# A change to a kernel

A Trainium2 kernel in Tile. Each change is traced through the code before it is run; then its result is given, and at the end why.

## The inputs

From the reference program:

~~~python
kernel_name = 'mk_seq_postln_d1_jaxref_r4_a0e41a'
_drawn_inputs = setup_inputs
def setup_inputs(seed: int=0):
    np.random.seed(seed)
    _w = jnp.asarray
    def _L0_attn_setup():
        import jax, jax.numpy as jnp
        import numpy as np
        D_MODEL, D_STATE, D_CONV, EXPAND = (256, 16, 4, 2)
        D_INNER = EXPAND * D_MODEL
        BATCH, SEQ = (2, 1024)
        key = jax.random.key(seed)
        ks = jax.random.split(key, 6)
        s = 0.02
        return {'input_tensor': jax.random.normal(ks[0], (BATCH, SEQ, D_MODEL), jnp.float32), 'W_in': jax.random.normal(ks[1], (D_MODEL, 2 * D_INNER), jnp.float32) * s, 'conv_w': jax.random.normal(ks[2], (D_INNER, 1, D_CONV), jnp.float32) * s, 'conv_b': jnp.zeros((D_INNER,), jnp.float32), 'W_x': jax.random.normal(ks[3], (D_INNER, 2 * D_STATE + 1), jnp.float32) * s, 'A_log': jnp.log(jnp.arange(1, D_STATE + 1, dtype=jnp.float32)), 'D_param': jnp.ones((D_INNER,), jnp.float32), 'W_out': jax.random.normal(ks[4], (D_INNER, D_MODEL), jnp.float32) * s}
    _L0_attn_in = _L0_attn_setup()
    def _L0_ffn_setup():
        import jax, jax.numpy as jnp
        import numpy as np
        D_MODEL, D_FF, N_EXP = (256, 1024, 8)
        key = jax.random.key(seed)
        ks = jax.random.split(key, 8)
        s = lambda fan_in: 1.0 / np.sqrt(fan_in)
        x = jax.random.normal(ks[0], (4, 512, D_MODEL), dtype=jnp.float32)
        Wr = jax.random.uniform(ks[1], (N_EXP, D_MODEL), jnp.float32, -s(D_MODEL), s(D_MODEL))
        br = jax.random.uniform(ks[2], (N_EXP,), jnp.float32, -s(D_MODEL), s(D_MODEL))
        W1 = jax.random.uniform(ks[3], (N_EXP, D_FF, D_MODEL), jnp.float32, -s(D_MODEL), s(D_MODEL))
        b1 = jax.random.uniform(ks[4], (N_EXP, D_FF), jnp.float32, -s(D_MODEL), s(D_MODEL))
        W2 = jax.random.uniform(ks[5], (N_EXP, D_MODEL, D_FF), jnp.float32, -s(D_FF), s(D_FF))
        b2 = jax.random.uniform(ks[6], (N_EXP, D_MODEL), jnp.float32, -s(D_FF), s(D_FF))
        return {'x': x, 'Wr': Wr, 'br': br, 'W1': W1, 'b1': b1, 'W2': W2, 'b2': b2}
    _L0_ffn_in = _L0_ffn_setup()
    _d = {'L0_attn_input_tensor': _L0_attn_in['input_tensor'], 'L0_attn_W_in': _L0_attn_in['W_in'], 'L0_attn_conv_w': _L0_attn_in['conv_w'], 'L0_attn_conv_b': _L0_attn_in['conv_b'], 'L0_attn_W_x': _L0_attn_in['W_x'], 'L0_attn_A_log': _L0_attn_in['A_log'], 'L0_attn_D_param': _L0_attn_in['D_param'], 'L0_attn_W_out': _L0_attn_in['W_out'], 'L0_ffn_Wr': _L0_ffn_in['Wr'], 'L0_ffn_br': _L0_ffn_in['br'], 'L0_ffn_W1': _L0_ffn_in['W1'], 'L0_ffn_b1': _L0_ffn_in['b1'], 'L0_ffn_W2': _L0_ffn_in['W2'], 'L0_ffn_b2': _L0_ffn_in['b2']}
    _x0 = _d['L0_attn_input_tensor']
    _d['L0_attn_input_tensor'] = jax.random.normal(jax.random.fold_in(jax.random.key(seed), 1), (1, 4096, 256), dtype=_x0.dtype)
    del _x0
    return _d
def setup_inputs(seed=0):
    import zlib
    import numpy as np
    out = dict(_drawn_inputs(seed))
    spreads = {'L0_attn_conv_b': (0.0, 0.354), 'L0_attn_D_param': (1.0, 0.6)}
    factors = {'L0_attn_W_in': 3.15,
     'L0_attn_conv_w': 8.0,
     'L0_attn_W_x': 8.0,
     'L0_attn_A_log': 8.0,
     'L0_attn_W_out': 2.937,
     'L0_ffn_b1': 4.035,
     'L0_ffn_b2': 3.17}
    for name, (base, spread) in spreads.items():
        noise = np.random.default_rng([zlib.crc32(name.encode()), seed]).standard_normal(out[name].shape)
        drawn = base * np.exp(spread * noise) if base else spread * noise
        out[name] = jnp.asarray(drawn.astype(out[name].dtype))
    for name, factor in factors.items():
        out[name] = (out[name] * factor).astype(out[name].dtype)
    return out
~~~

## The kernel

This version passes the check below. Parts that the changes do not touch are left out, as marked.

~~~python
from contextlib import ExitStack
import concourse.bass as bass
import concourse.tile as tile
from concourse import mybir
from concourse._compat import with_exitstack
from concourse.masks import make_identity
F32 = mybir.dt.float32
I32 = mybir.dt.int32
BF16 = mybir.dt.bfloat16
AF = mybir.ActivationFunctionType
ALU = mybir.AluOpType
AX = mybir.AxisListType
PSUM = bass.MemoryType.PSUM
DRAM = bass.MemoryType.DRAM
P = 128
T, D = 4096, 256
DI, NS, KC = 512, 16, 4
NE, FF = 8, 1024
TB = 512
NB = T // TB
JT = TB // P
NT = T // P
DC = D // P
CC = DI // P
FC = FF // P
NSB = (T + NE * (P - 1)) // P
EARLY = {n: -(-(n * TB - NE * (P - 1)) // P) for n in (3, 5, 6)}
SURE = 32
WARM = 12
AHEAD = 2
SLOTS = 3
RUN = -(-(SURE - EARLY[6]) // SLOTS)
ROOM = (8, 8, 8, 48, 48)
EXTRA, LESS, MORE = len(ROOM), min(ROOM), max(ROOM)
LONG = {EARLY[6] + SLOTS * n: n for n in range(EXTRA)}
assert EXTRA <= RUN and sorted(ROOM) == list(ROOM)
SELDOM = SURE - 4
EPS = 1e-5
Q, H = 32, 64
OFF = 2 * NE * T
XW = 2 * NS + 1
NM = NE + 1
LROWS = NE * T // P + 1
O2 = DC * FF
OB = O2 + FC * D
OC = OB + FC
WROW = OC + D
RD, RB, RC = 0, 32, 64
NR = RC + NS
ROUND = """
    project.0:0 gauge:1 gate:2 project.1:0 tokens_of:4 taps.0:0 gauge_out:1 taps.1:0
    project.2:0 project.3:0 taps.2:0 project_out.0:2 taps.3:0 rank:3 project_out.1:2
    project_out.2:2 blocks_of:3 look_weights:0 project.4:0 project.5:0 look_out:1
    project.6:0 scan:1 project_out.3:2 choose:2 look:0 project.7:0
"""
ROUNDS = 12
QUARTERS = {
    7: "030001202020010100010001000",
    8: "001000000010110110000000021",
    9: "100001011000101000000001001",
    10: "000000000000110000110000222",
    11: "000100000000000000000000000",
}
LOG_SERIES = (0.33333338, 0.19999444, 0.14308298, 0.1071537, 0.1214478)
@with_exitstack
# ... lines 66 to 82 left out
):
    nc = tc.nc
    ctx.enter_context(tc.manual_schedule(engines={mybir.EngineType.PE}))
    const = ctx.enter_context(tc.tile_pool(name="const", bufs=1))
    dram = ctx.enter_context(tc.tile_pool(name="dram", bufs=1, space=DRAM))
    ps = ctx.enter_context(tc.tile_pool(name="ps", bufs=3, space=PSUM))
    a2 = ctx.enter_context(tc.tile_pool(name="a2", bufs=2))
    a3 = ctx.enter_context(tc.tile_pool(name="a3", bufs=3))
    def bank(tag, name, bufs=None):
        return ps.tile([P, 512], F32, tag=tag, name=name, bufs=bufs)
    x1d = dram.tile([T + 1, D], F32, name="x1d")
    lists = dram.tile([LROWS * P, 1], I32, name="lists")
    st = {}
    def load(i):
        xTb = a2.tile([P, DC, TB], F32, tag="xTb", name=f"xTb{i}")
        at = slice(i * TB, (i + 1) * TB)
        if i:
            nc.sync.dma_start(xTb, xT[:, at].rearrange("(c p) t -> p c t", p=P))
        xb = a2.tile([P, JT, D + NM], F32, tag="xb", name=f"xb{i}")
        st[i] = {"xTb": xTb, "xb": xb}
    def load_rows(i):
        nc.sync.dma_start(
            st[i]["xb"][:, :, 0:D], x[i * TB : (i + 1) * TB, :].rearrange("(j p) d -> p j d", p=P)
        )
    load(0)
    win = const.tile([P, DC, 2 * DI], F32, name="win")
    first = TB // 2
    def columns(at):
        nc.sync.dma_start(win[:, :, at], W_in[:, at].rearrange("(c p) n -> p c n", p=P))
    for at in (slice(0, first), slice(first, TB)):
# ... lines 113 to 118 left out
    cw = const.tile([P, CC, KC], F32, name="cw")
    nc.scalar.dma_start(cw, conv_w.rearrange("(c p) k -> p c k", p=P))
    cb = const.tile([P, CC], F32, name="cb")
    nc.scalar.dma_start(cb, conv_b)
    columns(slice(DI, 2 * DI))
    wr = const.tile([P, DC, Q], F32, name="wr")
# ... lines 125 to 127 left out
    wx = const.tile([P, CC, H], F32, name="wx")
    nc.vector.memset(wx, 0.0)
    al = const.tile([NS, 1], F32, name="al")
    dp = const.tile([P, CC], F32, name="dp")
    wout = const.tile([P, CC, D + NM], F32, name="wout")
    brb = const.tile([P, NE], F32, name="brb")
    nega = const.tile([NS, 1], F32, name="nega")
    def load_later():
        nc.sync.dma_start(wx[:, :, 0:XW], W_x.rearrange("(c p) n -> p c n", p=P))
        nc.sync.dma_start(al, A_log)
        nc.sync.dma_start(dp, D_param)
        nc.sync.dma_start(woutT, W_outT.rearrange("(c p) n -> p c n", p=P))
        nc.sync.dma_start(wout[:, :, 0:D], W_out.rearrange("(c p) d -> p c d", p=P))
        nc.sync.dma_start(brb, br.to_broadcast([P, NE]))
        nc.sync.dma_start(x1d[T : T + 1, :], parts_[P - 1 : P, 0:D])
        nc.sync.dma_start(lists.rearrange("(p n) one -> p (n one)", p=P), noone)
    eps = const.tile([P, 1], F32, name="eps")
    nc.gpsimd.memset(eps, EPS)
    ident = const.tile([P, P], F32, name="ident")
    make_identity(nc, ident)
    ones = const.tile([P, P], F32, name="ones")
    nc.gpsimd.memset(ones, 1.0)
    idle = bank("tr", "idle", 2)
    for n in range(WARM):
        nc.tensor.transpose(idle[:, n % 4 * P : (n % 4 + 1) * P], ident, ident)
    def iota(shape, pattern, base, channel, name, dtype=F32):
        t = const.tile(shape, dtype, name=name)
        nc.gpsimd.iota(
            t, pattern=pattern, base=base, channel_multiplier=channel,
            allow_small_or_imprecise_dtypes=True,
        )
        return t
    back = iota([P, NE], [[-1, NE]], NE, 0, "back")
    part = iota([P, 1], [[0, 1]], 0, 1, "part")
    blockno = iota([P, NSB], [[P, NSB]], 0, 0, "blockno")
    blockoff = iota([P, NSB], [[P, NSB]], OFF, 0, "blockoff")
    tokenno = iota([P, NT], [[P, NT]], 0, 1, "tokenno", I32)
    noone = iota([P, LROWS], [[0, LROWS]], T, 0, "noone", I32)
    oneb = const.tile([P, P], BF16, name="oneb")
    nc.vector.tensor_copy(oneb, ones)
    trib = const.tile([P, P], BF16, name="trib")
    nc.gpsimd.affine_select(
        trib, oneb, pattern=[[1, P]], compare_op=ALU.is_gt, fill=0.0, base=0,
        channel_multiplier=-1,
    )
    sr = const.tile([P, JT, NR], F32, name="sr")
    nc.gpsimd.memset(sr, 0.0)
    parts_ = const.tile([P, TB], F32, name="parts_")
    nc.gpsimd.memset(parts_, 0.0)
    ones8 = const.tile([P, NE], F32, name="ones8")
    nc.gpsimd.memset(ones8, 1.0)
    earlier = const.tile([P, NB + 1, NE], BF16, name="earlier")
# ... lines 180 to 183 left out
    def layernorm(pool, rows, done, name):
        n = rows.shape[0]
        st = pool.tile([P, 6], F32, tag="st", name=f"st{name}")[0:n, :]
        nc.vector.bn_stats(st, rows)
        mv = pool.tile([P, 2], F32, tag="mv", name=f"mv{name}")[0:n, :]
        nc.vector.bn_aggr(mv, st)
        sd = pool.tile([P, 1], F32, tag="sd", name=f"sd{name}")[0:n, :]
        nc.scalar.activation(sd, mv[:, 1:2], AF.Sqrt, bias=eps[0:n, :])
        nc.vector.reciprocal(sd, sd)
        nc.vector.tensor_scalar(done, rows, mv[:, 0:1], sd, ALU.subtract, ALU.mult)
    index, weights, further = {}, {}, {}
    taken = iota([P, NE], [[T, NE]], 0, 0, "taken")
    held = []
    spare = const.tile([1, NSB - SURE], I32, name="spare")
    expertno = iota([P, NE], [[1, NE]], 0, 0, "expertno")
    r1 = ctx.enter_context(tc.tile_pool(name="r1", bufs=1))
    def order(b0, b):
        if b0 == EARLY[6] and b < SURE - b0:
            b = b % SLOTS * RUN + b // SLOTS
        return slice(b, b + 1)
    def table(b0, nb, columns, rows, early):
        def small(tag, shape, dtype=F32):
            return r1.tile([P, *shape], dtype, tag=tag, name=f"{tag}{b0}")
        def wide(a, n=nb):
            return a.unsqueeze(1).to_broadcast([P, n, NE])
        def number(n):
            return blockno[:, 0:n].unsqueeze(2).to_broadcast([P, n, NE])
        pn = bank("tr", f"pn{b0}", 2)
        nc.tensor.matmul(
            pn[:, 0:NE], lhsT=oneb, rhs=earlier[:, columns, :], start=True, stop=True
        )
        up = small("up", [NE], I32)
        nc.vector.tensor_scalar(
            up, pn[:, 0:NE], 0.0 if early else float(P - 1), None, ALU.add
        )
        nc.vector.tensor_scalar(up, up, -P, None, ALU.bitwise_and)
        whole = small("whole", [NE])
        nc.vector.tensor_tensor(whole, up, taken, ALU.subtract)
        longer = 0 if early else EXTRA
        if longer:
            def down(tag, rows):
                t = small(tag, [NE], I32)
                nc.vector.tensor_scalar(t, pn[:, 0:NE], float(P - 1 - rows), None, ALU.add)
                nc.vector.tensor_scalar(t, t, -P, None, ALU.bitwise_and)
                return t
# ... lines 229 to 272 left out
            )
            used = small("used", [longer])
            nc.vector.tensor_reduce(used, mine, AX.X, ALU.add)
            nc.vector.scalar_tensor_tensor(
                blockno[:, 0:longer], used, -float(OFF), blockno[:, 0:longer], ALU.mult, ALU.add
            )
            nc.vector.tensor_scalar(key, low, -float(P + OFF), None, ALU.add)
            nc.vector.tensor_tensor(key, key, at, ALU.subtract)
            nc.vector.tensor_tensor(mine, mine, wide(key, longer), ALU.mult)
            row_of = small("row_of", [longer])
            nc.vector.tensor_reduce(row_of, mine, AX.X, ALU.add)
        ends = small("ends", [NE])
        nc.vector.tensor_tensor_scan(ends, ones8, whole, 0.0, ALU.mult, ALU.add)
        starts = small("starts", [NE])
        nc.vector.tensor_tensor(starts, ends, whole, ALU.subtract)
        if not early:
            total = const.tile([1, 1], I32, name="total")
# ... lines 290 to 294 left out
        if longer:
            nc.vector.tensor_scalar(shift, shift, base[:, 2:3], None, ALU.subtract)
        past = small("past", [nb, NE])
        nc.vector.tensor_tensor(past, wide(ends), number(nb), ALU.is_le)
        here = small("here", [nb, NE])
        nc.vector.tensor_tensor(here, wide(starts), number(nb), ALU.is_le)
        nc.vector.tensor_tensor(here, here, past, ALU.subtract)
        nc.vector.tensor_tensor(here, here, wide(shift), ALU.mult)
        row = small("row", [nb + longer])
        nc.vector.tensor_reduce(row[:, 0:nb], here, AX.X, ALU.add)
        if longer:
            nc.vector.tensor_tensor(row[:, 0:longer], row[:, 0:longer], row_of, ALU.add)
            nc.vector.tensor_scalar(
                row[:, longer:nb], row[:, longer:nb], base[:, 0:1], None, ALU.subtract
            )
            nc.vector.scalar_tensor_tensor(
                row[:, nb:], row_of, float(P), blockoff[:, 0:longer], ALU.add, ALU.add
            )
        nc.vector.tensor_tensor(row[:, 0:nb], row[:, 0:nb], blockoff[:, 0:nb], ALU.add)
        n = nb + longer
        own = small("own", [n])[0:n, :]
        nc.vector.tensor_tensor(own, row[0:n, :], ident[0:n, 0:n], ALU.mult)
        line = small("line", [1])[0:n, :]
        nc.vector.tensor_reduce(line, own, AX.X, ALU.add)
        lineno = small("lineno", [1], I32)[0:n, :]
        nc.vector.tensor_scalar(lineno, line, 1.0 / P, float(LROWS - 1), ALU.mult, ALU.min)
        entries = small("entries", [P], I32)[0:n, :]
        nc.gpsimd.indirect_dma_start(
            out=entries, out_offset=None,
            in_=lists.rearrange("(r c) one -> r (c one)", c=P),
            in_offset=bass.IndirectOffsetOnAxis(ap=lineno, axis=0),
        )
        eb = small("eb", [nb])
        nc.vector.tensor_reduce(eb, past, AX.X, ALU.add)
        if longer:
            nc.vector.tensor_tensor(eb[:, 0:longer], eb[:, 0:longer], expert_of, ALU.add)
        nc.vector.tensor_scalar(eb, eb, float(P), None, ALU.mult)
        if not early:
            nc.vector.tensor_scalar(
                spare, eb[0:1, SURE - b0 : NSB - b0], float((NE - 1) * P), None, ALU.min
# ... lines 335 to 340 left out
        widx = const.tile([P, nb], I32, name=f"widx{b0}")
        nc.vector.tensor_scalar(widx, eb, part, None, ALU.add)
        for b in range(min(nb, SURE - b0)):
            weights[b0 + b] = widx[:, order(b0, b)]
        if early:
            left = small("left", [NE])
            nc.vector.tensor_scalar(left, starts, -1.0, float(nb * P), ALU.mult, ALU.add)
            nc.vector.scalar_tensor_tensor(left, left, 0.0, whole, ALU.max, ALU.min)
            nc.vector.tensor_tensor(taken, taken, left, ALU.add)
        def lookup():
            pi = bank("tr", f"pi{b0}", 2)
            numbers = small("numbers", [P])[0:n, :]
            nc.vector.tensor_copy(numbers, entries)
            nc.tensor.transpose(pi[:, 0:n], numbers, ident[0:n, 0:n])
            tidx = const.tile([P, n], I32, name=f"tidx{b0}")
            nc.vector.tensor_copy(tidx, pi[:, 0:n])
            for b in range(nb):
                index[b0 + b] = rows, tidx[:, order(b0, b)]
            for b, x in LONG.items() if longer else ():
                further[b] = tidx[:, nb + x : nb + x + 1]
        return lookup
    m2 = ctx.enter_context(tc.tile_pool(name="m2", bufs=2))
    m3 = ctx.enter_context(tc.tile_pool(name="m3", bufs=3))
    held_weights = [const.tile([P, WROW], F32, name=f"we{n}") for n in range(SLOTS)]
    woutT = held_weights[-1][:, 0 : DC * DI].rearrange("p (c n) -> p c n", c=DC)
    def router_weights():
        pw = bank("tr", "pw", 2)
        for dc in range(DC):
            nc.tensor.matmul(
                pw[:, 0:NE], lhsT=ones, rhs=wr[:, dc, 0:NE], start=(dc == 0), stop=(dc == DC - 1)
            )
        mean = const.tile([P, NE], F32, name="mean")
        nc.vector.tensor_scalar(mean, pw[:, 0:NE], 1.0 / D, None, ALU.mult)
        nc.vector.tensor_tensor(
            wr[:, :, 0:NE], wr[:, :, 0:NE], mean.unsqueeze(1).to_broadcast([P, DC, NE]),
            ALU.subtract,
        )
    xgs, wes, turned, hid, last, open_, ys = {}, {}, {}, {}, {}, {}, {}
    xgf, openf, yf, ends_, wide_, xss, seldom_in = {}, {}, {}, {}, {}, {}, []
    current = 0
    def gather(to, rows, at):
        nc.gpsimd.indirect_dma_start(
            out=to, out_offset=None, in_=x1d[0:rows, :],
            in_offset=bass.IndirectOffsetOnAxis(ap=at, axis=0),
        )
    def prefetch(b):
        for n in range(b, min(b + AHEAD, SURE - 1) + 1):
            if n in index and n not in xgs:
                xgs[n] = m3.tile([P, D], F32, tag="xg", name=f"xg{n}", bufs=4)
                gather(xgs[n], *index[n])
                if n in LONG:
                    ends_[n] = a2.tile([P, CC, KC - 1 + TB], F32, tag="xc", name=f"long{n}")
                    ends_[n] = ends_[n].rearrange("p c t -> p (c t)")
                    gather(ends_[n][:, 0:D], index[n][0], further[n])
                    xgf[n] = ends_[n][:, 0:D]
            if n in weights and n not in wes:
                wes[n] = held_weights[n % SLOTS]
                nc.gpsimd.indirect_dma_start(
                    out=wes[n][:, :], out_offset=None, in_=experts,
                    in_offset=bass.IndirectOffsetOnAxis(ap=weights[n], axis=0),
                    bounds_check=NE * P - 1, oob_is_err=False,
                )
    def more_of(b):
        return ROOM[LONG[b]] if b in LONG else 0
    def tile_of(b):
        return Q if more_of(b) <= Q else H
    def buffer(b):
        if b not in wide_:
            wide_[b] = a3.tile([P, CC, TB], F32, tag="sg", name=f"wide{b}")
            wide_[b] = wide_[b].rearrange("p c t -> p (c t)")
        return wide_[b]
    def seldom_rows():
        if not seldom_in:
            rows = a3.tile([P, CC, TB], F32, tag="cv", name="seldom")
            seldom_in.append(rows.rearrange("p c t -> p (c t)"))
        return seldom_in[0]
    def turn(b):
        n = P + more_of(b)
        px = bank("tr", f"pg{b}", 2)
        for dc in range(DC):
            at = slice(dc * P, (dc + 1) * P)
            nc.tensor.transpose(px[:, at], xgs[b][:, at], ident)
            if b in LONG:
                nc.tensor.transpose(px[:, D + dc * P : D + (dc + 1) * P], xgf[b][:, at], ident)
        if b in LONG:
            turned[b] = buffer(b)[:, FC * n : (FC + DC) * n]
        elif b >= SURE:
            turned[b] = seldom_rows()[:, (NSB - SURE) * D :][:, 0 : DC * P]
        else:
            turned[b] = m2.tile([P, DC * P], F32, tag="xgT", name=f"xgT{b}")
        for at, rows in ((0, P), (P, n - P)):
            if rows:
                first = DC * at
                nc.vector.tensor_copy(
                    turned[b].rearrange("p (c t) -> p c t", t=n)[:, :, at : at + rows],
                    px[:, first : first + D].rearrange("p (c t) -> p c t", t=P)[:, :, 0:rows],
                )
    def hidden(b, half):
        we, xgT, w = wes[b], turned[b], P + more_of(b)
        if half == 0:
            if b in LONG:
                hid[b] = buffer(b)[:, 0 : FC * w].rearrange("p (c t) -> p c t", t=w)
            else:
                hid[b] = m2.tile([P, FC, P], F32, tag="hT", name=f"hT{b}")
        hT = hid[b]
        per = 512 // P if b not in LONG else 2
# ... lines 447 to 465 left out
    def close(b, half):
        we, hT = wes[b], hid[b]
        if half == 0:
            open_[b] = bank("o", f"pe{b}")
        py = open_[b]
        def out_weights(fc):
            return we[:, O2 + fc * D : O2 + (fc + 1) * D]
# ... lines 473 to 479 left out
        if b in LONG:
            openf[b], n, w = bank("o", f"pf{b}"), more_of(b), tile_of(b)
            for fc in range(FC):
                g = fc * w % P
                nc.tensor.matmul(
                    openf[b][g : g + n, 0:D], lhsT=hT[:, fc, P:], rhs=out_weights(fc),
                    start=(fc < P // w), stop=(fc >= FC - P // w), tile_position=(0, g),
                )
        xss[b] = m2.tile([P, D], F32, tag="xs", name=f"xs{b}")
        with tc.issue_after(last[b].ins):
            nc.vector.tensor_tensor(xss[b], xgs[b], we[:, OC : OC + D], ALU.add)
        if b != SELDOM:
            finish(b)
    def finish(b):
        we, py, xs = wes[b], open_[b], xss[b]
        r = m2.tile([P, D], F32, tag="r", name=f"r{b}")
        nc.vector.tensor_tensor(r, py[:, 0:D], xs, ALU.add)
        ys[b] = m2.tile([P, D], F32, tag="y", name=f"y{b}")
        layernorm(m2, r, ys[b], f"m{b}")
        if b in LONG:
            m = more_of(b)
            xs, r, yf[b] = (ends_[b][0:m, n * D : (n + 1) * D] for n in (1, 2, 3))
            nc.vector.tensor_tensor(xs, xgf[b][0:m, :], we[0:m, OC : OC + D], ALU.add)
            for g in range(0, P, tile_of(b)):
                nc.vector.tensor_tensor(r, openf[b][g : g + m, 0:D], r if g else xs, ALU.add)
            layernorm(m2, r, yf[b], f"f{b}")
    def scatter(b):
        for rows, at in ((ys[b], index[b][1]), *(((yf[b], further[b][0 : more_of(b), :]),) if b in LONG else ())):
            moved = nc.gpsimd.indirect_dma_start(
                out=out, out_offset=bass.IndirectOffsetOnAxis(ap=at, axis=0),
                in_=rows, in_offset=None, bounds_check=T - 1, oob_is_err=False,
            )
            tc.declare_no_dep(moved.ins, group="rows", reason="blocks have no row in common")
            tc.add_to_no_dep_group("rows", moved.ins)
    def seldom():
        with tc.If(held[1] > (SURE - EARLY[6]) * P, preferred_fallthrough_block=False):
            with tc.For_i(0, NSB - SURE) as n:
                b = SURE
                at = seldom_rows()[:, bass.ds(n * D, D)]
                wes[b] = held_weights[SELDOM % SLOTS]
                row = nc.values_load(
                    spare[0:1, bass.ds(n, 1)], engines=[mybir.EngineType.SP],
                    min_val=0, max_val=(NE - 1) * P,
                )
                nc.sync.dma_start(wes[b], experts[bass.ds(row, P), :])
                one = m2.tile([P, D], F32, tag="y", name="seldom_x")
                nc.sync.dma_start(one, at)
# ... lines 527 to 533 left out
    def blocks():
        nonlocal current
        for b in range(SURE):
            current = b
            if b - 1 == SELDOM:
                seldom()
                finish(SELDOM)
            prefetch(b)
            if SELDOM - 6 <= b < SELDOM - 2:
                for n in range(SURE + b - SELDOM + 6, NSB, 4):
                    gather(seldom_rows()[:, (n - SURE) * D : (n - SURE + 1) * D], *index[n])
            if 0 < b:
                scatter(b - 1)
            for n in range(b + 2, NSB, 2) if b >= SURE - 2 else ():
                ys[n] = seldom_rows()[:, (n - SURE) * D : (n - SURE + 1) * D]
                scatter(n)
            if b not in turned:
                turn(b)
            hidden(b, 0)
# ... lines 553 to 562 left out
    def expert(n=1):
        for _ in range(n):
            next(quarters)
    def taps(i, c):
        acc, xc = st[i]["acc", c], st[i]["xc"]
        for k in range(KC - 1):
            nc.vector.scalar_tensor_tensor(
                acc, xc[:, c, k : k + TB], cw[:, c, k : k + 1], acc, ALU.mult, ALU.add
            )
    banks = {}
    def urgent(step):
        def ahead(i):
            with tc.high_priority():
                step(i)
        return ahead
    def project(i, c):
        s = st[i]
        xTb = s["xTb"]
        if c == 0:
            if i == 0:
                s["xc"] = a2.tile([P, CC, KC - 1 + TB], F32, tag="xc", name="xc0")
                nc.gpsimd.memset(s["xc"][:, :, 0 : KC - 1], 0.0)
            s["cv"] = a3.tile([P, CC, TB], F32, tag="cv", name=f"cv{i}")
            s["sg"] = a3.tile([P, CC, TB], F32, tag="sg", name=f"sg{i}")
        xc, cv, sg = s["xc"], s["cv"], s["sg"]
        def products(c, at):
            if c not in banks:
                banks[c] = bank("mm", f"pm{i}_{c}")
            for dc in range(DC):
                nc.tensor.matmul(
                    banks[c][:, at], lhsT=win[:, dc, c * P : (c + 1) * P], rhs=xTb[:, dc, at],
                    start=(dc == 0), stop=(dc == DC - 1),
                )
# ... lines 596 to 605 left out
        else:
            nc.scalar.copy(xc[:, c, KC - 1 :], pm)
            acc = a3.tile([P, TB], F32, tag="acc", name=f"acc{i}_{c}")
# ... lines 609 to 615 left out
        if c == CC and i + 1 < NB:
            after = st[i + 1]["xc"] = a2.tile(
# ... lines 618 to 621 left out
    def gauge(i):
        s_, cv = st[i], st[i]["cv"]
        px = bank("tr", f"px{i}", 2)
        for c in range(CC):
            g = c % 2 * H
            nc.tensor.matmul(
                px[g : g + H, :], lhsT=wx[:, c, :], rhs=cv[:, c, :],
                start=(c < 2), stop=(c >= CC - 2), tile_position=(0, g),
            )
        s_["pxs"] = a2.tile([P, TB], F32, tag="pxs", name=f"pxs{i}", bufs=1)
        nc.scalar.copy(s_["pxs"], px)
    @urgent
    def gauge_out(i):
# ... lines 635 to 640 left out
        def by_state(a):
            return a.unsqueeze(2).to_broadcast([P, JT, NS])
        xd = a2.tile([P, JT, XW], F32, tag="xd", name=f"xd{i}", bufs=1)
        parts = a2.tile([P, JT, 2, XW], F32, tag="parts", name=f"parts{i}", bufs=1)
# ... lines 645 to 648 left out
        e = a2.tile([P, JT], F32, tag="e", name=f"e{i}")
# ... lines 650 to 655 left out
        s = a2.tile([P, JT], F32, tag="s", name=f"s{i}")
# ... lines 657 to 659 left out
        w = a2.tile([P, JT], F32, tag="w", name=f"w{i}")
        nc.vector.tensor_tensor(w, s, s, ALU.mult)
        q = a2.tile([P, JT], F32, tag="q", name=f"q{i}")
# ... lines 663 to 666 left out
        delta = a2.tile([P, JT], F32, tag="delta", name=f"delta{i}")
# ... lines 668 to 675 left out
    def scan(i):
# ... lines 677 to 681 left out
        dA = a2.tile([NS, TB], F32, tag="dA", name=f"dA{i}", bufs=1)
        nc.scalar.activation(dA, pt[RD : RD + NS, :], AF.Exp, scale=nega)
        dBx = a2.tile([NS, TB], F32, tag="dBx", name=f"dBx{i}", bufs=1)
        nc.vector.tensor_tensor(dBx, pt[RB : RB + NS, :], cv[0:NS, 0, :], ALU.mult)
        h = a2.tile([NS, TB], F32, tag="h", name=f"h{i}")
# ... lines 687 to 692 left out
        for n in range(2):
# ... lines 694 to 697 left out
            )
    def upper(rows):
        return parts_[rows, :].bitcast(BF16).rearrange("p (t two) -> p t two", two=2)[:, :, 1]
    @urgent
    def gate(i):
        cv, sg = st[i]["cv"], st[i]["sg"]
        py = bank("o", f"py{i}")
        nc.tensor.matmul(py, lhsT=oneb, rhs=upper(slice(0, P)), start=True, stop=True)
        for c in range(CC):
            nc.vector.scalar_tensor_tensor(
                cv[:, c, :], cv[:, c, :], dp[:, c : c + 1], py, ALU.mult, ALU.add
            )
            eng = nc.vector if c in ((0, 1, 2, 3) if i >= NB - 2 else (1, 2, 3)) else nc.gpsimd
            eng.tensor_tensor(sg[:, c, :], cv[:, c, :], sg[:, c, :], ALU.mult)
    rxs = {}
    def look(i):
        prx = bank("tr", f"prx{i}", 2)
        n = TB // 2
        rows = woutT if i == "w" else st[i]["xTb"]
# ... lines 717 to 724 left out
        rxs[i] = a2.tile([P, n], F32, tag="rx", name=f"rx{i}", bufs=3)
        nc.scalar.copy(rxs[i], prx[:, 0:n])
    @urgent
    def look_out(i):
# ... lines 729 to 733 left out
        rows = wout if i == "w" else st[i]["xb"]
        beside = rows[:, :, D : D + NM].rearrange("p (h s) e -> p h s e", s=2)
        parts = a2.tile([P, 2, DC, 2, NM], F32, tag="rparts", name=f"rparts{i}", bufs=1)
# ... lines 737 to 740 left out
    def project_out(i, j):
        s_, sg, xb = st[i], st[i]["sg"], st[i]["xb"]
        po = bank("o", f"po{i}_{j}")
        for c in range(CC):
            nc.tensor.matmul(
                po[:, 0 : D + NM], lhsT=sg[:, c, j * P : (j + 1) * P], rhs=wout[:, c, :],
                start=(c == 0), stop=(c == CC - 1),
            )
        nc.vector.tensor_tensor(xb[:, j, :], po[:, 0 : D + NM], xb[:, j, :], ALU.add)
        if j == 0:
            s_["sq"] = a2.tile([P, JT], F32, tag="sqa", name=f"sqa{i}")
        squares = a2.tile([P, D], F32, tag="sta", name=f"sta{i}_{j}")
        nc.scalar.activation(
            squares, xb[:, j, 0:D], AF.Square, bias=xb[:, j, D + NE : D + NM],
            accum_out=s_["sq"][:, j : j + 1],
        )
        if j < JT - 1:
            return
        sd = s_["sd"] = a2.tile([P, JT], F32, tag="sda", name=f"sda{i}")
        nc.scalar.activation(sd, s_["sq"], AF.Sqrt, scale=1.0 / D, bias=eps)
        nc.vector.reciprocal(sd, sd)
        nm = a2.tile([P, JT], F32, tag="nma", name=f"nma{i}")
        nc.vector.tensor_tensor(nm, xb[:, :, D + NE], sd, ALU.mult)
        x1 = a2.tile([P, JT, D], F32, tag="x1", name=f"x1{i}", bufs=1)
        for j in range(JT):
            nc.scalar.activation(
                x1[:, j, :], xb[:, j, 0:D], AF.Identity,
                scale=sd[:, j : j + 1], bias=nm[:, j : j + 1],
            )
        nc.sync.dma_start(
            x1d[i * TB : (i + 1) * TB, :].rearrange("(j p) d -> p j d", p=P), x1
        )
    def choose(i):
        sd = st[i]["sd"]
        def by_expert(a):
            return a.unsqueeze(2).to_broadcast([P, JT, NE])
        def by_token(a):
            return a.unsqueeze(1).to_broadcast([P, JT, NE])
        lg = a2.tile([P, JT, NE], F32, tag="lg", name=f"lg{i}")
        nc.vector.tensor_tensor(lg, st[i]["xb"][:, :, D : D + NE], by_expert(sd), ALU.mult)
        nc.vector.tensor_tensor(lg, lg, by_token(brb), ALU.add)
        best = a2.tile([P, JT], F32, tag="best", name=f"best{i}")
        nc.vector.tensor_reduce(best, lg, AX.X, ALU.max)
        nc.vector.tensor_tensor(lg, lg, by_expert(best), ALU.is_equal)
        nc.vector.tensor_tensor(lg, lg, by_token(back), ALU.mult)
        nc.vector.tensor_reduce(best, lg, AX.X, ALU.max)
        oh = a2.tile([P, JT, NE], BF16, tag="oh", name=f"oh{i}")
        nc.vector.tensor_tensor(oh, by_token(back), by_expert(best), ALU.is_equal)
        here = a2.tile([P, NE], F32, tag="here", name=f"here{i}")
        nc.vector.tensor_reduce(here, oh.rearrange("p j e -> p e j"), AX.X, ALU.add)
        nc.vector.tensor_tensor(earlier[:, i + 1, :], earlier[:, i, :], here, ALU.add)
        st[i]["oh"], st[i]["best"] = oh, best
    @urgent
    def rank(i):
# ... lines 795 to 809 left out
        rk = a2.tile([P, JT, NE], F32, tag="rk", name=f"rk{i}")
        nc.vector.tensor_tensor(rk, prv.rearrange("p (j e) -> p j e", e=NE), oh, ALU.mult)
        nc.vector.tensor_reduce(best, rk, AX.X, ALU.add)
        at = a2.tile([P, JT], I32, tag="at", name=f"at{i}")
        nc.vector.tensor_copy(at, best)
        for j in range(JT):
            moved = nc.gpsimd.indirect_dma_start(
                out=lists, out_offset=bass.IndirectOffsetOnAxis(ap=at[:, j : j + 1], axis=0),
                in_=tokenno[:, i * JT + j : i * JT + j + 1], in_offset=None,
            )
            tc.declare_no_dep(moved.ins, group="lists", reason="tokens have no place in common")
            tc.add_to_no_dep_group("lists", moved.ins)
    lookups = {}
    @urgent
    def blocks_of(i):
        done = len(weights)
        if i + 1 in EARLY:
            lookups[i] = table(done, EARLY[i + 1] - done, i + 1, (i + 1) * TB, True)
        elif i == NB - 1:
            lookups[i] = table(done, NSB - done, NB, T + 1, False)
        prefetch(current)
    @urgent
    def tokens_of(i):
        if i in lookups:
            lookups[i]()
            prefetch(current)
    def have(i):
        return 0 <= i < NB
    steps = dict(
        project=project, taps=taps, gauge=gauge, gauge_out=gauge_out, scan=scan, gate=gate,
        look=look, look_out=look_out, project_out=project_out, choose=choose, rank=rank,
        blocks_of=blocks_of, tokens_of=tokens_of,
    )
    for r in range(ROUNDS):
        if have(r + 1):
            load(r + 1)
        if r == 0:
# ... lines 847 to 868 left out
    for _ in quarters:
# ... lines 870 to 874 left out
def kernel(**inputs):
# ... lines 876 to 878 left out
    def given(name):
        return np.asarray(inputs[name])
# ... lines 881 to 902 left out
    args = [
        nc.dram_tensor(k, v.shape, mybir.dt.from_np(v.dtype), kind="ExternalInput").ap()
        for k, v in arrays.items()
    ]
    args.append(nc.dram_tensor("out_0", (T, D), F32, kind="ExternalOutput").ap())
# ... lines 908 to 912 left out
~~~

## The check

Each version is built for the chip and then run in the instruction-level simulator with its race detector on. The run must end, and the outputs must be finite and agree with the reference within bounds. A version can fail by a data race, a semaphore race, a deadlock, NaN or inf, wrong values, a read of memory that it has not written, or a refusal by the build. The simulator fills memory that was never written with NaN and refuses most reads of bytes that still belong to an earlier tile. Tile gives a tile its slot at its first write; tiles of one tag take their slots in the order in which the code first writes them, while other ready work may be reordered; a deadlock over slots is found when the kernel is built. The race detector takes semaphore waits and drains, with what follows from them, as order. Queue order serves between TensorE's matmuls and transposes, except in the row-tile case below; on another engine it does not order a compute instruction's write after an earlier compute instruction's read, whatever the distance. It also counts as data races, when nothing orders them, two engines on one PSUM bank and 32-partition quadrant, reads included; two matmuls from different row tiles of one tiling mode into one bank and quadrant; and two Pool instructions in which different Q7 cores both read or both write the same 16 partitions, the cores being counted from each operand's start partition. A wait on an engine's compute instruction covers its earlier compute instructions. Most reads of SBUF or PSUM bytes last written under another tensor's name are refused, padding included.

## Change 1, to the kernel above

~~~diff
--- before.py
+++ after.py
@@ -40,7 +40,9 @@
 OFF = 2 * NE * T
 XW = 2 * NS + 1
 NM = NE + 1
-LROWS = NE * T // P + 1
+ROW = D + 16
+X1S = 2
+NOONE = NE * T
 O2 = DC * FF
 OB = O2 + FC * D
 OC = OB + FC
@@ -48,18 +50,18 @@
 RD, RB, RC = 0, 32, 64
 NR = RC + NS
 ROUND = """
-    project.0:0 gauge:1 gate:2 project.1:0 tokens_of:4 taps.0:0 gauge_out:1 taps.1:0
-    project.2:0 project.3:0 taps.2:0 project_out.0:2 taps.3:0 rank:3 project_out.1:2
-    project_out.2:2 blocks_of:3 look_weights:0 project.4:0 project.5:0 look_out:1
-    project.6:0 scan:1 project_out.3:2 choose:2 look:0 project.7:0
+    project.0:0 gauge:1 gate:2 project.1:0 taps.0:0 gauge_out:1 taps.1:0 project.2:0
+    project.3:0 taps.2:0 project_out.0:2 taps.3:0 rank:3 project_out.1:2 project_out.2:2
+    blocks_of:3 look_weights:0 project.4:0 project.5:0 look_out:1 project.6:0 scan:1
+    project_out.3:2 choose:2 look:0 project.7:0
 """
 ROUNDS = 12
 QUARTERS = {
-    7: "030001202020010100010001000",
-    8: "001000000010110110000000021",
-    9: "100001011000101000000001001",
-    10: "000000000000110000110000222",
-    11: "000100000000000000000000000",
+    7: "03001202020010100010001000",
+    8: "00100000010110110000000021",
+    9: "10001011000101000000001001",
+    10: "00000000000110000110000222",
+    11: "00010000000000000000000000",
 }
 LOG_SERIES = (0.33333338, 0.19999444, 0.14308298, 0.1071537, 0.1214478)
 @with_exitstack
@@ -90,8 +92,7 @@
     a3 = ctx.enter_context(tc.tile_pool(name="a3", bufs=3))
     def bank(tag, name, bufs=None):
         return ps.tile([P, 512], F32, tag=tag, name=name, bufs=bufs)
-    x1d = dram.tile([T + 1, D], F32, name="x1d")
-    lists = dram.tile([LROWS * P, 1], I32, name="lists")
+    x1d = dram.tile([NE * T + 1, ROW], I32, name="x1d")
     st = {}
     def load(i):
         xTb = a2.tile([P, DC, TB], F32, tag="xTb", name=f"xTb{i}")
@@ -139,8 +140,7 @@
         nc.sync.dma_start(woutT, W_outT.rearrange("(c p) n -> p c n", p=P))
         nc.sync.dma_start(wout[:, :, 0:D], W_out.rearrange("(c p) d -> p c d", p=P))
         nc.sync.dma_start(brb, br.to_broadcast([P, NE]))
-        nc.sync.dma_start(x1d[T : T + 1, :], parts_[P - 1 : P, 0:D])
-        nc.sync.dma_start(lists.rearrange("(p n) one -> p (n one)", p=P), noone)
+        nc.sync.dma_start(x1d[NOONE : NOONE + 1, :], noone.bitcast(I32))
     eps = const.tile([P, 1], F32, name="eps")
     nc.gpsimd.memset(eps, EPS)
     ident = const.tile([P, P], F32, name="ident")
@@ -162,7 +162,12 @@
     blockno = iota([P, NSB], [[P, NSB]], 0, 0, "blockno")
     blockoff = iota([P, NSB], [[P, NSB]], OFF, 0, "blockoff")
     tokenno = iota([P, NT], [[P, NT]], 0, 1, "tokenno", I32)
-    noone = iota([P, LROWS], [[0, LROWS]], T, 0, "noone", I32)
+    x1s = [const.tile([P, JT, ROW], F32, name=f"x1{n}") for n in range(X1S)]
+    for x1 in x1s:
+        nc.gpsimd.memset(x1[:, :, D:ROW], 0.0)
+    noone = const.tile([1, ROW], F32, name="noone")
+    nc.gpsimd.memset(noone, 0.0)
+    nc.gpsimd.memset(noone[:, D : D + 1].bitcast(I32), T)
     oneb = const.tile([P, P], BF16, name="oneb")
     nc.vector.tensor_copy(oneb, ones)
     trib = const.tile([P, P], BF16, name="trib")
@@ -191,7 +196,7 @@
         nc.scalar.activation(sd, mv[:, 1:2], AF.Sqrt, bias=eps[0:n, :])
         nc.vector.reciprocal(sd, sd)
         nc.vector.tensor_scalar(done, rows, mv[:, 0:1], sd, ALU.subtract, ALU.mult)
-    index, weights, further = {}, {}, {}
+    index, weights, further, token = {}, {}, {}, {}
     taken = iota([P, NE], [[T, NE]], 0, 0, "taken")
     held = []
     spare = const.tile([1, NSB - SURE], I32, name="spare")
@@ -201,7 +206,7 @@
         if b0 == EARLY[6] and b < SURE - b0:
             b = b % SLOTS * RUN + b // SLOTS
         return slice(b, b + 1)
-    def table(b0, nb, columns, rows, early):
+    def table(b0, nb, columns, early):
         def small(tag, shape, dtype=F32):
             return r1.tile([P, *shape], dtype, tag=tag, name=f"{tag}{b0}")
         def wide(a, n=nb):
@@ -212,6 +217,9 @@
         nc.tensor.matmul(
             pn[:, 0:NE], lhsT=oneb, rhs=earlier[:, columns, :], start=True, stop=True
         )
+        if not early:
+            counts = small("counts", [NE])
+            nc.vector.tensor_copy(counts, pn[:, 0:NE])
         up = small("up", [NE], I32)
         nc.vector.tensor_scalar(
             up, pn[:, 0:NE], 0.0 if early else float(P - 1), None, ALU.add
@@ -276,6 +284,9 @@
             nc.vector.scalar_tensor_tensor(
                 blockno[:, 0:longer], used, -float(OFF), blockno[:, 0:longer], ALU.mult, ALU.add
             )
+            lim = small("lim", [nb + longer])
+            nc.vector.tensor_tensor(whose, mine, wide(counts, longer), ALU.mult)
+            nc.vector.tensor_reduce(lim[:, nb:], whose, AX.X, ALU.add)
             nc.vector.tensor_scalar(key, low, -float(P + OFF), None, ALU.add)
             nc.vector.tensor_tensor(key, key, at, ALU.subtract)
             nc.vector.tensor_tensor(mine, mine, wide(key, longer), ALU.mult)
@@ -299,6 +310,13 @@
         here = small("here", [nb, NE])
         nc.vector.tensor_tensor(here, wide(starts), number(nb), ALU.is_le)
         nc.vector.tensor_tensor(here, here, past, ALU.subtract)
+        if longer:
+            held_by = small("held_by", [nb, NE])
+            nc.vector.tensor_tensor(held_by, here, wide(counts), ALU.mult)
+            nc.vector.tensor_reduce(lim[:, 0:nb], held_by, AX.X, ALU.add)
+            nc.vector.tensor_tensor(
+                lim[:, 0:longer], lim[:, 0:longer], lim[:, nb:], ALU.add
+            )
         nc.vector.tensor_tensor(here, here, wide(shift), ALU.mult)
         row = small("row", [nb + longer])
         nc.vector.tensor_reduce(row[:, 0:nb], here, AX.X, ALU.add)
@@ -312,18 +330,18 @@
             )
         nc.vector.tensor_tensor(row[:, 0:nb], row[:, 0:nb], blockoff[:, 0:nb], ALU.add)
         n = nb + longer
-        own = small("own", [n])[0:n, :]
-        nc.vector.tensor_tensor(own, row[0:n, :], ident[0:n, 0:n], ALU.mult)
-        line = small("line", [1])[0:n, :]
-        nc.vector.tensor_reduce(line, own, AX.X, ALU.add)
-        lineno = small("lineno", [1], I32)[0:n, :]
-        nc.vector.tensor_scalar(lineno, line, 1.0 / P, float(LROWS - 1), ALU.mult, ALU.min)
-        entries = small("entries", [P], I32)[0:n, :]
-        nc.gpsimd.indirect_dma_start(
-            out=entries, out_offset=None,
-            in_=lists.rearrange("(r c) one -> r (c one)", c=P),
-            in_offset=bass.IndirectOffsetOnAxis(ap=lineno, axis=0),
-        )
+        tidx = const.tile([P, n], I32, name=f"tidx{b0}")
+        if early:
+            nc.vector.tensor_scalar(tidx, row, part, None, ALU.add)
+        else:
+            nc.vector.tensor_scalar(row, row, part, None, ALU.add)
+            nc.vector.tensor_tensor(lim, row, lim, ALU.is_lt)
+            nc.vector.scalar_tensor_tensor(row, row, -float(NOONE), lim, ALU.add, ALU.mult)
+            nc.vector.tensor_scalar(tidx, row, float(NOONE), None, ALU.add)
+        for b in range(nb):
+            index[b0 + b] = tidx[:, order(b0, b)]
+        for b, x in LONG.items() if longer else ():
+            further[b] = tidx[:, nb + x : nb + x + 1]
         eb = small("eb", [nb])
         nc.vector.tensor_reduce(eb, past, AX.X, ALU.add)
         if longer:
@@ -347,18 +365,6 @@
             nc.vector.tensor_scalar(left, starts, -1.0, float(nb * P), ALU.mult, ALU.add)
             nc.vector.scalar_tensor_tensor(left, left, 0.0, whole, ALU.max, ALU.min)
             nc.vector.tensor_tensor(taken, taken, left, ALU.add)
-        def lookup():
-            pi = bank("tr", f"pi{b0}", 2)
-            numbers = small("numbers", [P])[0:n, :]
-            nc.vector.tensor_copy(numbers, entries)
-            nc.tensor.transpose(pi[:, 0:n], numbers, ident[0:n, 0:n])
-            tidx = const.tile([P, n], I32, name=f"tidx{b0}")
-            nc.vector.tensor_copy(tidx, pi[:, 0:n])
-            for b in range(nb):
-                index[b0 + b] = rows, tidx[:, order(b0, b)]
-            for b, x in LONG.items() if longer else ():
-                further[b] = tidx[:, nb + x : nb + x + 1]
-        return lookup
     m2 = ctx.enter_context(tc.tile_pool(name="m2", bufs=2))
     m3 = ctx.enter_context(tc.tile_pool(name="m3", bufs=3))
     held_weights = [const.tile([P, WROW], F32, name=f"we{n}") for n in range(SLOTS)]
@@ -378,21 +384,22 @@
     xgs, wes, turned, hid, last, open_, ys = {}, {}, {}, {}, {}, {}, {}
     xgf, openf, yf, ends_, wide_, xss, seldom_in = {}, {}, {}, {}, {}, {}, []
     current = 0
-    def gather(to, rows, at):
+    def gather(to, at):
         nc.gpsimd.indirect_dma_start(
-            out=to, out_offset=None, in_=x1d[0:rows, :],
+            out=to.bitcast(I32), out_offset=None, in_=x1d,
             in_offset=bass.IndirectOffsetOnAxis(ap=at, axis=0),
         )
     def prefetch(b):
         for n in range(b, min(b + AHEAD, SURE - 1) + 1):
             if n in index and n not in xgs:
-                xgs[n] = m3.tile([P, D], F32, tag="xg", name=f"xg{n}", bufs=4)
-                gather(xgs[n], *index[n])
+                xgs[n] = m3.tile([P, ROW], F32, tag="xg", name=f"xg{n}", bufs=4)
+                gather(xgs[n], index[n])
+                token[n] = xgs[n][:, D : D + 1].bitcast(I32)
                 if n in LONG:
                     ends_[n] = a2.tile([P, CC, KC - 1 + TB], F32, tag="xc", name=f"long{n}")
                     ends_[n] = ends_[n].rearrange("p c t -> p (c t)")
-                    gather(ends_[n][:, 0:D], index[n][0], further[n])
-                    xgf[n] = ends_[n][:, 0:D]
+                    xgf[n] = ends_[n][:, 3 * D : 3 * D + ROW]
+                    gather(xgf[n], further[n])
             if n in weights and n not in wes:
                 wes[n] = held_weights[n % SLOTS]
                 nc.gpsimd.indirect_dma_start(
@@ -424,8 +431,6 @@
                 nc.tensor.transpose(px[:, D + dc * P : D + (dc + 1) * P], xgf[b][:, at], ident)
         if b in LONG:
             turned[b] = buffer(b)[:, FC * n : (FC + DC) * n]
-        elif b >= SURE:
-            turned[b] = seldom_rows()[:, (NSB - SURE) * D :][:, 0 : DC * P]
         else:
             turned[b] = m2.tile([P, DC * P], F32, tag="xgT", name=f"xgT{b}")
         for at, rows in ((0, P), (P, n - P)):
@@ -487,7 +492,7 @@
                 )
         xss[b] = m2.tile([P, D], F32, tag="xs", name=f"xs{b}")
         with tc.issue_after(last[b].ins):
-            nc.vector.tensor_tensor(xss[b], xgs[b], we[:, OC : OC + D], ALU.add)
+            nc.vector.tensor_tensor(xss[b], xgs[b][:, 0:D], we[:, OC : OC + D], ALU.add)
         if b != SELDOM:
             finish(b)
     def finish(b):
@@ -498,13 +503,16 @@
         layernorm(m2, r, ys[b], f"m{b}")
         if b in LONG:
             m = more_of(b)
-            xs, r, yf[b] = (ends_[b][0:m, n * D : (n + 1) * D] for n in (1, 2, 3))
-            nc.vector.tensor_tensor(xs, xgf[b][0:m, :], we[0:m, OC : OC + D], ALU.add)
+            xs, r, yf[b] = (ends_[b][0:m, n * D : (n + 1) * D] for n in (0, 1, 2))
+            nc.vector.tensor_tensor(xs, xgf[b][0:m, 0:D], we[0:m, OC : OC + D], ALU.add)
             for g in range(0, P, tile_of(b)):
                 nc.vector.tensor_tensor(r, openf[b][g : g + m, 0:D], r if g else xs, ALU.add)
             layernorm(m2, r, yf[b], f"f{b}")
     def scatter(b):
-        for rows, at in ((ys[b], index[b][1]), *(((yf[b], further[b][0 : more_of(b), :]),) if b in LONG else ())):
+        further_rows = ()
+        if b in LONG:
+            further_rows = ((yf[b], xgf[b][0 : more_of(b), D : D + 1].bitcast(I32)),)
+        for rows, at in ((ys[b], token[b]), *further_rows):
             moved = nc.gpsimd.indirect_dma_start(
                 out=out, out_offset=bass.IndirectOffsetOnAxis(ap=at, axis=0),
                 in_=rows, in_offset=None, bounds_check=T - 1, oob_is_err=False,
@@ -515,7 +523,7 @@
         with tc.If(held[1] > (SURE - EARLY[6]) * P, preferred_fallthrough_block=False):
             with tc.For_i(0, NSB - SURE) as n:
                 b = SURE
-                at = seldom_rows()[:, bass.ds(n * D, D)]
+                at = seldom_rows()[:, bass.ds(n * ROW, D)]
                 wes[b] = held_weights[SELDOM % SLOTS]
                 row = nc.values_load(
                     spare[0:1, bass.ds(n, 1)], engines=[mybir.EngineType.SP],
@@ -541,11 +549,13 @@
             prefetch(b)
             if SELDOM - 6 <= b < SELDOM - 2:
                 for n in range(SURE + b - SELDOM + 6, NSB, 4):
-                    gather(seldom_rows()[:, (n - SURE) * D : (n - SURE + 1) * D], *index[n])
+                    rows = seldom_rows()[:, (n - SURE) * ROW : (n - SURE + 1) * ROW]
+                    gather(rows, index[n])
+                    token[n] = rows[:, D : D + 1].bitcast(I32)
             if 0 < b:
                 scatter(b - 1)
             for n in range(b + 2, NSB, 2) if b >= SURE - 2 else ():
-                ys[n] = seldom_rows()[:, (n - SURE) * D : (n - SURE + 1) * D]
+                ys[n] = seldom_rows()[:, (n - SURE) * ROW : (n - SURE) * ROW + D]
                 scatter(n)
             if b not in turned:
                 turn(b)
@@ -749,9 +759,8 @@
         nc.vector.tensor_tensor(xb[:, j, :], po[:, 0 : D + NM], xb[:, j, :], ALU.add)
         if j == 0:
             s_["sq"] = a2.tile([P, JT], F32, tag="sqa", name=f"sqa{i}")
-        squares = a2.tile([P, D], F32, tag="sta", name=f"sta{i}_{j}")
         nc.scalar.activation(
-            squares, xb[:, j, 0:D], AF.Square, bias=xb[:, j, D + NE : D + NM],
+            x1s[i % X1S][:, j, 0:D], xb[:, j, 0:D], AF.Square, bias=xb[:, j, D + NE : D + NM],
             accum_out=s_["sq"][:, j : j + 1],
         )
         if j < JT - 1:
@@ -761,15 +770,15 @@
         nc.vector.reciprocal(sd, sd)
         nm = a2.tile([P, JT], F32, tag="nma", name=f"nma{i}")
         nc.vector.tensor_tensor(nm, xb[:, :, D + NE], sd, ALU.mult)
-        x1 = a2.tile([P, JT, D], F32, tag="x1", name=f"x1{i}", bufs=1)
+        x1 = x1s[i % X1S]
+        nc.gpsimd.tensor_copy(
+            x1[:, :, D].bitcast(I32), tokenno[:, i * JT : (i + 1) * JT]
+        )
         for j in range(JT):
             nc.scalar.activation(
-                x1[:, j, :], xb[:, j, 0:D], AF.Identity,
+                x1[:, j, 0:D], xb[:, j, 0:D], AF.Identity,
                 scale=sd[:, j : j + 1], bias=nm[:, j : j + 1],
             )
-        nc.sync.dma_start(
-            x1d[i * TB : (i + 1) * TB, :].rearrange("(j p) d -> p j d", p=P), x1
-        )
     def choose(i):
         sd = st[i]["sd"]
         def by_expert(a):
@@ -814,31 +823,25 @@
         nc.vector.tensor_copy(at, best)
         for j in range(JT):
             moved = nc.gpsimd.indirect_dma_start(
-                out=lists, out_offset=bass.IndirectOffsetOnAxis(ap=at[:, j : j + 1], axis=0),
-                in_=tokenno[:, i * JT + j : i * JT + j + 1], in_offset=None,
-            )
-            tc.declare_no_dep(moved.ins, group="lists", reason="tokens have no place in common")
-            tc.add_to_no_dep_group("lists", moved.ins)
-    lookups = {}
+                out=x1d, out_offset=bass.IndirectOffsetOnAxis(ap=at[:, j : j + 1], axis=0),
+                in_=x1s[i % X1S][:, j, :].bitcast(I32), in_offset=None,
+            )
+            tc.declare_no_dep(moved.ins, group="placed", reason="tokens have no place in common")
+            tc.add_to_no_dep_group("placed", moved.ins)
     @urgent
     def blocks_of(i):
         done = len(weights)
         if i + 1 in EARLY:
-            lookups[i] = table(done, EARLY[i + 1] - done, i + 1, (i + 1) * TB, True)
+            table(done, EARLY[i + 1] - done, i + 1, True)
         elif i == NB - 1:
-            lookups[i] = table(done, NSB - done, NB, T + 1, False)
+            table(done, NSB - done, NB, False)
         prefetch(current)
-    @urgent
-    def tokens_of(i):
-        if i in lookups:
-            lookups[i]()
-            prefetch(current)
     def have(i):
         return 0 <= i < NB
     steps = dict(
         project=project, taps=taps, gauge=gauge, gauge_out=gauge_out, scan=scan, gate=gate,
         look=look, look_out=look_out, project_out=project_out, choose=choose, rank=rank,
-        blocks_of=blocks_of, tokens_of=tokens_of,
+        blocks_of=blocks_of,
     )
     for r in range(ROUNDS):
         if have(r + 1):
~~~

### Trace

1. Hunks in diff order.
- Constants: `ROW = 272`, `X1S = 2`, `NOONE = 32768`; `LROWS` goes.
- `ROUND` loses `tokens_of:4`, and each `QUARTERS` string loses one character.
- `x1d` becomes `[32769, 272]` I32, and `lists` goes.
- `load_later` writes only row `NOONE`.
- `x1s` (two const tiles) and `noone [1, 272]` are added.
- `table` gains `counts`, `lim` and `held_by`, forms `tidx` directly, and loses the list gather and `lookup`.
- `gather` reads all of `x1d`; `xg` widens to 272, and `token` views its column 256.
- The long block's pieces move inside its `xc` tile.
- The seldom stride becomes 272, and its transposed rows use tag `xgT`.
- `project_out` squares into `x1s` and drops the `sta` and `x1` tiles.
- `rank` scatters whole rows.

2. Round strings. The old round has 8+7+6+6 = 27 steps and the new one 26. The string for 7, `030001202...`, becomes `03001202...`, which drops the zero at position 4, where `tokens_of` stood. Strings 8 to 11 drop a zero at the same place. All are 26 long.

3. Is an index present when a block needs it? `EARLY` = {3: 5, 5: 13, 6: 17}. Tables come at i=2, 4, 5, 7, that is rounds 5, 7, 8, 10. The index is now set in `blocks_of(i)`, before the next round's old `tokens_of`, so it exists earlier than before. `rank:3` precedes `blocks_of:3` in the round, so the scatters for tokens up to i are written before `prefetch(current)` issues a gather.

4. Are index values in the same units as the limit? `taken` starts at e*T and `whole = up - taken`, so `pn` already contains e*T plus the count. `counts` is therefore the end row of expert e. For an expert with e=3 and 500 tokens, counts = 12288+500. The last block starts at 12288+384, and part 115 gives 12787 < 12788, true; part 116 gives false, so (row-32768)*0+32768 = NOONE. All values are below 2^24 and exact.

5. Blocks beyond the total: `here` is zero, so row = `blockoff` >= 65536 and lim is 0, giving NOONE. An unused further block has `mine` zero, so `lim[:, nb:]` is 0 and its row is above 65536; NOONE again. A used long block has `blockno` lowered by 65536, so `here` is 0; adding `lim[:, nb:]` supplies the limit. `mine` is multiplied by `key` only after `whose` was formed. The first definition of `whose` is in lines left out, so its shape cannot be confirmed here.

6. Early tables drop the `min` clamp. At i=2 there are 1536 tokens, and full blocks number at least ceil((1536-1016)/128) = 5, exactly nb. So each early block is full, `here` is one-hot, and all 128 rows have been scattered. The 13 and 17 figures follow the same formula. No unwritten row is addressed.

7. The old code took a diagonal of `row`; now every partition's copy matters. `pn` comes from an all-ones lhsT, so it is equal in all partitions. `eb` was already used on all 128 in `widx`, beside the same `past`. How `base` is filled is left out.

8. Row contents. `x1s` columns 256..271 are zeroed, column 256 is then written by the Pool copy of `tokenno[:, 4i:4i+4]` (shape [P,4] both sides), and 0:256 by Identity. The Pool copy of integers to 4095 is exact. `noone` is written in full, with T at column 256. Its DMA into `x1d[NOONE]` comes from `load_later`, whose call is in lines left out. A padding row then carries token 4096, which `bounds_check=T - 1` drops.

9. Reuse of `x1s`. In round r, `project_out.0` writes buffer (r-2)%2 while `rank` reads (r-3)%2, always the other one. `rank(r-4)` was written in the previous round, and its read is an ordinary dependency of the Square. The group `"placed"` exempts only scatters from one another, and their token rows are distinct. Gathers are outside the group and name all of `x1d`, so read-after-write and write-after-read are tracked.

10. Lifetime of `xg`, now read by `scatter`. In iteration b, `prefetch(b)` writes up to b+2, then `scatter(b - 1)` reads xg[b-1]. Live: b-1, b, b+1, b+2, four slots with `bufs=4`. The slot for b+2 was b-2's, whose scatter came in iteration b-1. At 29, `finish(SELDOM)` and then scatter(28) still leave 28..31. No cycle appears; an urgent prefetch uses the same `current`.

11. Long tile: 4*515 = 2060 floats; the pieces are 0:256, 256:512, 512:768 and the gathered row 768:1040, disjoint. The token column is 1024, not touched by `xs`, `r` or `yf`. Transposes use columns below 256 of the view.

12. Seldom rows: NSB = 39, so 7*272 = 1904 <= 2048. The loop moves 256 columns at n*272, and the token at n*272+256 survives. The old transposed place at 1792 would overlap, but `turned[32]` now takes tag `xgT`. Block 29 is long and uses `buffer`, so the two slots suffice. Lines inside the loop are partly left out.

13. Space, bytes per partition. Const large: 8192+256+1024+4240+52320+1280+2048+1024+512 = 70896. Streams: xTb 8192, xb 8480, xc 16480, cv+sg 49152, acc 6144, pxs 2048, dA+dBx 4096, h 4096, parts+xd+rx+rparts about 4944. m2/m3: 2048+8192+6144+4352. x1s 8704. Sum near 203970; small tiles, new `noone` 1088 and `held_by` 704 included, add about 7.7K, giving about 211.6K against about 212,800. Growth is +2560 (x1s less x1, sta), +256, +32, +864, less about 1216, net about 2.5K. It appears to fit by about 1.3K, but tiles in left-out lines could alter this.

14. Operand rules. Bitcasts are between equal-size types; offset columns are [P,1] I32 views; no Pool instruction touches PSUM, as the copy of `counts` is on VectorE. DMA source and destination are both I32, so no cast arises. The source names unwritten `x1d` rows, but only indexed rows move.

15. Weighing. No certain fault was found. The riskiest new access is the gather from a mostly unwritten `x1d`, closed by `ALU.is_lt` against `lim` and the redirect to `NOONE`. The remaining doubt is the narrow space total, then the unseen table lines. Forecast: it passes.

Verdict before the run: it passes the check (chance of passing: 72 in 100).

### Result

The version passed the check.

## Why change 1 passed

A near version was refused by the build:

~~~text
ValueError: Not enough space for pool "m3" with 4.25 kb per partition, max_allocated=0 in MemoryType.SB. There was 3.375 kb per partition left
  Pool allocated at kernel.py:369
  line 913, in kernel: mamba_moe(tc, *args)
~~~

From that version to this one:

~~~diff
--- before.py
+++ after.py
@@ -93,5 +93,5 @@
     def bank(tag, name, bufs=None):
         return ps.tile([P, 512], F32, tag=tag, name=name, bufs=bufs)
-    x1d = dram.tile([NE * T + 1, ROW], F32, name="x1d")
+    x1d = dram.tile([NE * T + 1, ROW], I32, name="x1d")
     st = {}
     def load(i):
@@ -141,5 +141,5 @@
         nc.sync.dma_start(wout[:, :, 0:D], W_out.rearrange("(c p) d -> p c d", p=P))
         nc.sync.dma_start(brb, br.to_broadcast([P, NE]))
-        nc.sync.dma_start(x1d[NOONE : NOONE + 1, :], noone)
+        nc.sync.dma_start(x1d[NOONE : NOONE + 1, :], noone.bitcast(I32))
     eps = const.tile([P, 1], F32, name="eps")
     nc.gpsimd.memset(eps, EPS)
@@ -387,5 +387,5 @@
     def gather(to, at):
         nc.gpsimd.indirect_dma_start(
-            out=to, out_offset=None, in_=x1d,
+            out=to.bitcast(I32), out_offset=None, in_=x1d,
             in_offset=bass.IndirectOffsetOnAxis(ap=at, axis=0),
         )
@@ -760,7 +760,6 @@
         if j == 0:
             s_["sq"] = a2.tile([P, JT], F32, tag="sqa", name=f"sqa{i}")
-        squares = a2.tile([P, D], F32, tag="sta", name=f"sta{i}_{j}")
         nc.scalar.activation(
-            squares, xb[:, j, 0:D], AF.Square, bias=xb[:, j, D + NE : D + NM],
+            x1s[i % X1S][:, j, 0:D], xb[:, j, 0:D], AF.Square, bias=xb[:, j, D + NE : D + NM],
             accum_out=s_["sq"][:, j : j + 1],
         )
@@ -826,5 +825,5 @@
             moved = nc.gpsimd.indirect_dma_start(
                 out=x1d, out_offset=bass.IndirectOffsetOnAxis(ap=at[:, j : j + 1], axis=0),
-                in_=x1s[i % X1S][:, j, :], in_offset=None,
+                in_=x1s[i % X1S][:, j, :].bitcast(I32), in_offset=None,
             )
             tc.declare_no_dep(moved.ins, group="placed", reason="tokens have no place in common")
~~~

The tightest place is SBUF space. The message decides it: pool `m3` needs 4.25 kb per partition and 3.375 kb was left, so the near version was 0.875 kb short. The 4.25 kb is the widened gather tile, `xgs[n] = m3.tile([P, ROW], F32, tag="xg"` with `bufs=4`: 4 x 272 x 4 = 4352 bytes.

The near version still had `squares = a2.tile([P, D], F32, tag="sta"`. In `a2`, with two buffers, that is 2 x 256 x 4 = 2048 bytes. The passing version sends the Square result to `x1s[i % X1S][:, j, 0:D]`, a tile that exists already. That leaves 5.375 kb, so `m3` fits with 1.125 kb to spare, if nothing else in the space changed. The differing lines shown give no other size change.

The reuse is safe because only the accumulated sum of the Square is used, and the Identity activations later overwrite columns 0 to 255. Columns 256 to 271, with the token number, lie outside the Square's output. In round r, `project_out` takes block r-2 and `rank` takes block r-3, so they use different buffers. Tile orders the older scatter's read before the Square's write.

The I32 views change no byte count. What they prevent was not run.

On a chip. No chip run of this version is shown, and a pass in the simulator leaves that open.

The trace in hindsight. The forecast was right. Step 13 decided it: it counted `x1s` against the removed `x1` and `sta` and found a narrow fit. Its "about 1.3K" is an estimate; the message and the removed 2048 bytes give 1.125 kb, 1152 bytes. Its net growth recounts to 2496 bytes.

Step 5's "row = `blockoff` >= 65536" leaves out `base[:, 0:1]`, subtracted for blocks from `longer` on, whose value is in left-out lines. Steps 5, 7, 8 and 12 also rested on such lines for `whose`, `base`, the call of `load_later` and the seldom loop. The pass settles the space doubt and the build and values for these inputs. It does not show that the seldom loop ran.

To carry over. When a change widens rows and makes staging tiles permanent, add up the per-partition bytes with every buffer count, and see which scratch tile was dropped. Where scratch output is moved into a live tile, check its columns and that the tile's last reader is an earlier, tracked access.
